# A change to a kernel

A Trainium2 kernel in raw Bass. Each change is traced through the code before it is run; then its result is given, and at the end why.

## The inputs

The reference program's inputs, by name, type and shape:

~~~text
x: float32 [4, 256, 64, 64]
L0_conv_Wq: float32 [32, 256]
L0_conv_Wk: float32 [32, 256]
L0_conv_Wv: float32 [256, 256]
L0_conv_Wo: float32 [256, 256]
L0_conv_gamma: float32 [1]
L1_conv_mag_w: float32 [256, 256]
L1_conv_mag_b: float32 [256]
L1_conv_phase_w: float32 [512, 512]
L1_conv_phase_b: float32 [512]
L1_conv_mag_gamma: float32 [256]
L1_conv_mag_beta: float32 [256]
L1_conv_mag_mean: float32 [256]
L1_conv_mag_var: float32 [256]
L1_conv_phase_gamma: float32 [512]
L1_conv_phase_beta: float32 [512]
L1_conv_phase_mean: float32 [512]
L1_conv_phase_var: float32 [512]
L1_conv_alpha: float32 [1]
~~~

## The kernel

This version passes the check below. Parts that the changes do not touch are left out, as marked.

~~~python
import concourse.bass as bass
from concourse import mybir
from contextlib import ExitStack
B, C, HW = 4, 256, 64 * 64
DQK = 32
CT = C // 128
CH = 512
NCH = HW // CH
MT = HW // 128
SUB = CH // 128
ALL = B * NCH
ROWS, WID = CH // 64, 64
LOWN = CH // 4
SCALE = DQK ** -0.5
EPS = 1e-5
SHIFT = 9.0
EVEN_FIRST = NCH // 2 + 1
UW = C + 1
LEAD = 2
ROUND_X, ROUND_CONV, SCAN, NEGATIVE, QUERIES = 9, 14, 20, 26, 27
DOUBLE = (11, 13, 15, 16, 18, 25)
ND, NK = MT // 2, MT // 2
TURNED = range(NCH // 2, NCH)
RING = 4
RISE = 6
UNITS = [("d", i) for i in range(RISE)]
for i in range(ND - RISE):
    UNITS += [("k", i), ("d", RISE + i)]
UNITS += [("k", k) for k in range(ND - RISE, NK)]
AT = {unit: t for t, unit in enumerate(UNITS)}
EXP_AT = [AT["k", k] - 5 for k in range(NK)]
LOW_AT = [AT["k", k] - (3 if k < ND - RISE else 4) for k in range(NK)]
MAXIMA = [(j, m) for j in range(SUB) for m in range(NCH) if m not in TURNED] + [(j, m) for m in TURNED for j in range(SUB)]
def slot_of(j, m):
    return (m - TURNED[0]) * SUB + j
class Plan:
    def __init__(self, steps, before=None):
        self.numbered, self.number = {}, {}
        for t, tasks in sorted(steps.items()):
            self.numbered[t] = [(len(self.number) + i, task) for i, task in enumerate(tasks)]
            self.number.update({task: n for n, task in self.numbered[t]})
        self.uses = len(self.number) // 2
        assert len(self.number) % 2 == 0
        kind, turns = before or (None, 0)
        self.first = kind.first + turns if kind else 0
        self.start = kind.start + kind.uses * turns if kind else 0
def steps_with_maxima(steps, negmax_after=1):
    left = list(MAXIMA)
    t = 3
    while left:
        for _ in range(2 if t in DOUBLE else 1):
            j, m = left.pop(0)
            assert m not in TURNED or t > LOW_AT[slot_of(j, m)]
            steps.setdefault(t, []).append(("max", j, m))
        t += 1
    steps[t - 1 + negmax_after] = [("negmax",)]
    return steps
FULL = Plan(steps_with_maxima({0: [("kq",), ("u", 0)], 2: [("u", 1)], 5: [("y", 0)], 6: [("y", 1)], 20: [("low", 0)],
                               21: [("low", 1)], 22: [("high", 0)], 24: [("high", 1)]}, negmax_after=2))
LAST = Plan(steps_with_maxima({4: [("y", 0)], 5: [("y", 1)], 20: [("low", 0, 1)], 22: [("high", 0)], 24: [("high", 1)]}),
            before=(FULL, ALL - NCH))
FINAL = Plan({4: [("y", 0)], 5: [("y", 1)], 19: [("low", 0)], 20: [("low", 1)], 21: [("high", 0)], 23: [("high", 1)]},
             before=(LAST, NCH - 1))
TAIL = Plan({0: [("y", 0), ("y", 1), ("low", 0), ("low", 1), ("high", 0), ("high", 1)]}, before=(FINAL, 1))
MAXIMA_BY_KEYS = [(j, m) for m in range(NCH) for j in range(SUB)]
FIRST = [("wu", 0), ("wu", 1)] + [("max",) + jm for jm in MAXIMA_BY_KEYS] + [("negmax",)]
def attention_conv(nc, x, wqk, wv, wo, phase_w, mag_w, params, gamma, alpha, out, q_dram):
    f32, f32r, f16 = mybir.dt.float32, mybir.dt.float32r, mybir.dt.float16
    ALU, ACT, AX = mybir.AluOpType, mybir.ActivationFunctionType, mybir.AxisListType
    ds = bass.ds
    x_v = x.rearrange("b (t p) (k n) -> b k p t n", p=128, n=CH)
    out_v = out.rearrange("b (t p) (k n) -> b k p t n", p=128, n=CH)
    ctx = ExitStack()
    with ctx:
        def sb(name, shape, dt=f32):
            return ctx.enter_context(nc.sbuf_tensor(name, shape, dt))
        def sem(name):
            return ctx.enter_context(nc.semaphore(name))
# ... lines 79 to 81 left out
        ul = ul_flat[:, :].rearrange("p (m n) -> p m n", n=C)
        uh_next_flat, ul_next_flat = sb("uh_next", [128, SUB * UW], f16), sb("ul_next", [128, SUB * C], f16)
        uh_next = uh_next_flat[:, :].rearrange("p (m n) -> p m n", n=UW)
        ul_next = ul_next_flat[:, :].rearrange("p (m n) -> p m n", n=C)
        uh_dram = nc.dram_tensor("uh_scratch", (NCH, 128, SUB * UW), f16, kind="Internal").ap()
        ul_dram = nc.dram_tensor("ul_scratch", (NCH, 128, SUB * C), f16, kind="Internal").ap()
# ... lines 88 to 106 left out
        amax = sb("amax", [128, 2, NCH])
        bnd = sb("bnd", [128, 1 + CT])
# ... lines 109 to 112 left out
        ogain = sb("ogain", [128, B])
        xb, xr = sb("xb", [128, CT, CH]), sb("xr", [128, CT, CH])
        xbh, xbl = sb("xbh", [128, CT, CH], f32r), sb("xbl", [128, CT, CH], f32r)
# ... lines 116 to 126 left out
        low = sb("low", [128, CT, LOWN])
# ... lines 128 to 145 left out
        O = [ctx.enter_context(nc.psum_tensor(f"O{i}", [128, 512], f32)) for i in range(SUB)]
        S = [ctx.enter_context(nc.psum_tensor(f"S{i}", [128, 512], f32)) for i in range(2)]
        M = [ctx.enter_context(nc.psum_tensor(f"M{i}", [128, 512], f32)) for i in range(2)]
        PK = [[O[0], O[1], O[2]], [O[3], S[0], S[1]]]
# ... lines 150 to 152 left out
        xb_loaded, xr_loaded, xs_loaded = sem("xb_loaded"), sem("xr_loaded"), sem("xs_loaded")
        x_hi, x_split = [sem("even_hi"), sem("odd_hi")], [sem("even_split"), sem("odd_split")]
# ... lines 155 to 158 left out
        bound, reduced, sstep, scaled, dstep = sem("bound"), sem("reduced"), sem("sstep"), sem("scaled"), sem("dstep")
# ... lines 160 to 166 left out
        s_filled, probs_ready, lo_ready = sem("s_filled"), sem("probs_ready"), sem("lo_ready")
        slot_probs, slot_low, turn_seen = sem("slot_probs"), sem("slot_low"), sem("turn_seen")
        turned = [sem(f"turned{i}") for i in range(RING)]
        d_weighed, k_weighed, nmax_done, bias_ready = sem("d_weighed"), sem("k_weighed"), sem("nmax_done"), sem("bias_ready")
        pe_started = sem("pe_started")
        u_stored = sem("u_stored")
        u_direct_loaded, u_turned_loaded = sem("u_direct_loaded"), sem("u_turned_loaded")
        o02_out, o13_out, rs_step, on_ready = sem("o02_out"), sem("o13_out"), sem("rs_step"), sem("on_ready")
# ... lines 175 to 179 left out
        FB = (len(FIRST) + 1) // 2, len(FIRST) // 2
        def use(plan, g, n):
            return plan.uses * g + (FB[n % 2] + plan.start - plan.uses * plan.first + n // 2)
        def emptied(eng, plan, g, *tasks):
            for task in tasks:
                n = plan.number[task]
                eng.wait_ge(m_free[n % 2], use(plan, g, n) + 1)
        def kind_of(plan, kind):
            return [task for task in plan.number if task[0] == kind]
        def turns(eng, turn, before_image=None, before_last=None, image_end=None):
            inner = NCH - 1 if image_end else NCH
            with eng.Fori(0, B // 2 - 1) as pair_i:
                for parity in range(2):
                    if before_image:
                        before_image(pair_i * 2 + parity, parity)
                    with eng.Fori(0, inner) as c:
                        turn(pair_i * (2 * NCH) + parity * NCH + c, parity, c, FULL, scans=True)
                    if image_end:
                        image_end(pair_i * (2 * NCH) + parity * NCH + inner, parity, inner, scans=True)
            if before_image:
                before_image(B - 2, 0)
            with eng.Fori(0, inner) as c:
                turn((B - 2) * NCH + c, 0, c, FULL, scans=False)
            if image_end:
                image_end((B - 2) * NCH + inner, 0, inner, scans=False)
            if before_last:
                before_last()
            with eng.Fori(0, NCH - 1) as c:
                turn((B - 1) * NCH + c, 1, c, LAST, scans=False)
            turn(ALL - 1, 1, NCH - 1, FINAL, scans=False)
        HR = ROWS // 2
        def rows(buf, t, r):
            return buf[:, t, :, :].rearrange("p (h two) (w s) -> p two h w s", two=2, s=2)[:, r]
        def spread(buf, t):
            return buf[:, t, :].rearrange("p (h w a) -> p h w a", h=HR, a=1).to_broadcast([128, HR, WID // 2, 2])
        def split_frequencies(eng, ops, plan, g):
            emptied(eng, plan, g, ("y", 1))
            for t in range(CT):
                yp = y[:, t, :, :].rearrange("p r (w s) -> p s r w", s=2)
                ins = ops.tensor_tensor(pair[:, t, :, :], yp[:, 0], yp[:, 1], ALU.add)
            ins.then_inc(pairs_ready, 1)
            eng.wait_ge(pairs_ready, g + 1)
            pp = pair[:, :, :, :].rearrange("p t (h s) w -> p s (t h) w", s=2)
            ops.tensor_tensor(low4[:, :, :, :].rearrange("p t h w -> p (t h) w"), pp[:, 0], pp[:, 1],
                                    ALU.add).then_inc(low4_ready, 1)
            eng.wait_ge(low4_ready, g + 1)
            ops.tensor_tensor(low[:, :, :].rearrange("p t n -> p (t n)"),
                                    low4[:, :, :, :].rearrange("p t h w -> p (t h w)"),
                                    quarter[:, 0:1].to_broadcast([128, CT * LOWN]), ALU.mult).then_inc(low_ready, 1)
            eng.wait_ge(low_ready, g + 1)
            for t in range(CT):
                for r in range(2):
                    ins = ops.tensor_tensor(rows(high, t, r), rows(y, t, r), spread(low, t), ALU.subtract)
            ins.then_inc(high_ready, 1)
        def low_conv_in(eng, ops, g):
            eng.wait_ge(hh_ready, g + 1)
            for t in range(CT):
                for r in (0, HR):
                    ops.tensor_tensor(hl[:, t, 1 + r:1 + r + HR, :], high[:, t, r:r + HR, :],
                                            hh[:, t, 1 + r:1 + r + HR, :].bitcast(f32), ALU.subtract)
            ops.tensor_tensor(hl[:, :, 0, :], high[:, :, ROWS - 1, :], hh[:, :, 0, :].bitcast(f32), ALU.subtract)
            ops.tensor_tensor(ll[:, :, :], low[:, :, :], lh[:, :, :].bitcast(f32), ALU.subtract).then_inc(conv_in, 1)
        block = ctx.enter_context(nc.Block())
        @block.sync
        def _(sp):
# ... lines 245 to 256 left out
            def fetch_q(slot):
                for s in range(3):
                    src = q_dram[slot] if isinstance(slot, int) else q_dram[slot].rearrange("k q n -> (k q) n")
                    sp.dma_start(qraw[s * DQK:(s + 1) * DQK, :], src).then_inc(qraw_loaded, 16)
# ... lines 261 to 277 left out
            sp.dma_start(xr[:, :, :], x_v[B - 1, NCH - 1]).then_inc(xr_loaded, 16)
            def turn_slot(g, k):
                sp.wait_ge(slot_low, NK * g + k + 1)
                sp.wait_ge(k_weighed, NK * g + k + 1)
                sp.sem_inc(turn_seen, 1)
                sp.dma_start_transpose(pt[:, k % RING, :, :], pq[:, k % RING, :, :].rearrange("p v n -> p (v n)"))\
                    .then_inc(turned[k % RING], 16)
            def load_u(m, filled):
                sp.dma_start(uh_flat[:, m * SUB * UW:(m + 1) * SUB * UW], uh_dram[m]).then_inc(filled, 16)
                sp.dma_start(ul_flat[:, m * SUB * C:(m + 1) * SUB * C], ul_dram[m]).then_inc(filled, 16)
            def load_direct_u(g, m):
                sp.wait_ge(d_weighed, ND * g + SUB * (m + 1))
                load_u(m, u_direct_loaded)
            def load_turned_u(g, m):
                sp.wait_ge(k_weighed, NK * g + slot_of(SUB - 1, m) + 1 + RING)
                load_u(m, u_turned_loaded)
            def turn(g, parity, c, plan, scans, ends_image=False):
                slot = c if isinstance(c, int) else ds(c, 1)
                flat = (lambda dram: dram[slot]) if isinstance(c, int) else (lambda dram: dram[slot].rearrange("k q n -> (k q) n"))
                if plan is FULL:
                    sp.wait_ge(x_split[0], EVEN_FIRST + g)
                    gk = (g + 1 + NCH) % ALL
                    sp.dma_start(xb[:, :, :], x_v[ds(gk // NCH, 1), ds(gk % NCH, 1)]).then_inc(xb_loaded, 16)
                    sp.wait_ge(qsave_ready, NCH + g + 1)
                    sp.dma_start(flat(q_dram), qsave[96:128, :]).then_inc(qsave_free, 16)
                turn_slot(g, 0)
                if plan is not FINAL:
                    sp.wait_ge(qst_ready, g + 2)
                    if plan is FULL:
                        sp.wait_ge(qsave_free, 16 * (NCH + g + 2))
                    fetch_q((c + 2) % NCH if isinstance(c, int) else ds((c + 2) % NCH, 1))
                turn_slot(g, 1)
                if plan is FULL:
                    emptied(sp, plan, g, ("u", 1))
                    sp.dma_start(flat(uh_dram), uh_next_flat[:, :]).then_inc(u_stored, 16)
                    sp.dma_start(flat(ul_dram), ul_next_flat[:, :]).then_inc(u_stored, 16)
                sp.wait_ge(out_ready, g + 1)
                gp = (g + (ALL - 2)) % ALL
                sp.dma_start(out_v[ds(gp // NCH, 1), ds(gp % NCH, 1)], z[:, :, :]).then_inc(out_stored, 16)
                turn_slot(g, 2)
                if ends_image:
                    sp.wait_ge(u_stored, 32 * g + 64)
                    sp.sem_inc(turn_seen, 1)
                    load_direct_u(g, 0)
                turn_slot(g, 3)
                emptied(sp, plan, g, ("y", 1))
                if scans:
                    gs = (g + 2 * NCH) % ALL
                    sp.dma_start(xr[:, :, :], x_v[ds(gs // NCH, 1), ds(gs % NCH, 1)]).then_inc(xs_loaded, 16)
                else:
                    sp.dma_start(xr[:, :, :], x_v[ds(g // NCH, 1), ds(g % NCH, 1)]).then_inc(xr_loaded, 16)
                turn_slot(g, 4)
                if ends_image:
                    load_direct_u(g, 1)
                turn_slot(g, 5)
                turn_slot(g, 6)
                if ends_image:
                    load_turned_u(g, TURNED[0])
                turn_slot(g, 7)
                turn_slot(g, 8)
                if ends_image:
                    load_direct_u(g, 2)
                turn_slot(g, 9)
                turn_slot(g, 10)
                if ends_image:
                    load_turned_u(g, TURNED[1])
                turn_slot(g, 11)
                if scans:
                    sp.wait_ge(xs_scanned, g + 2)
                    sp.dma_start(xr[:, :, :], x_v[ds(g // NCH, 1), ds(g % NCH, 1)]).then_inc(xr_loaded, 16)
                turn_slot(g, 12)
                turn_slot(g, 13)
                if ends_image:
                    load_direct_u(g, 3)
                turn_slot(g, 14)
                turn_slot(g, 15)
                if ends_image:
                    load_turned_u(g, TURNED[2])
                    load_turned_u(g, TURNED[3])
            turns(sp, turn, image_end=lambda g, parity, c, scans: turn(g, parity, c, FULL, scans, ends_image=True))
            sp.wait_ge(out_ready, ALL + 1)
            sp.dma_start(out_v[B - 1, NCH - 2], z[:, :, :]).then_inc(out_stored, 16)
            for o in range(CT):
                sp.wait_ge(out_ready, ALL + 2 + o)
                sp.dma_start(out_v[B - 1, NCH - 1][:, o], z[:, o, :]).then_inc(out_stored, 16)
            sp.wait_ge(out_stored, 16 * (ALL + 2 + CT))
            sp.wait_ge(xb_loaded, 16 * (1 + ALL - NCH))
            sp.wait_ge(xs_loaded, 16 * (ALL - 2 * NCH))
            for i in range(RING):
                sp.wait_ge(turned[i], 16 * (1 + NK // RING * ALL))
            sp.wait_ge(u_stored, 32 * (1 + ALL - NCH))
            sp.wait_ge(u_direct_loaded, 16 + 128 * (B - 1))
            sp.wait_ge(u_turned_loaded, 16 + 128 * (B - 1))
# ... lines 371 to 374 left out
        def _(pe):
            def wide(bank, stat, mov, last=None):
                products = [(a, b) for pa, pb in ((0, 0), (0, 1), (1, 0)) for a, b in zip(stat[pa], mov[pb])]
                for i, (a, b) in enumerate(products):
                    ins = nc.tensor.matmul(bank, a, b, start=(i == 0), stop=(i == len(products) - 1))
                return ins
            def project_kq(bank, xs):
                return wide(bank[:, :], [[wkq[v][:, t, :] for t in range(CT)] for v in range(2)],
                            [[xs[v][:, t, :] for t in range(CT)] for v in range(2)])
            def project_u(bank, xs, half_i):
                for m in range(2):
                    px = slice((2 * half_i + m) * 128, (2 * half_i + m + 1) * 128)
                    ins = wide(bank[:, m * C:(m + 1) * C], [[xs[v][:, t, px] for t in range(CT)] for v in range(2)],
                               [[wu[v][:, t, :] for t in range(CT)] for v in range(2)])
                return ins
            def transposed(bank, h):
                for j in range(SUB):
                    ins = nc.tensor.transpose(bank[:, j * 128:(j + 1) * 128], oraw[:, j, h * 128:(h + 1) * 128], ident[:, :])
                return ins
            def low_conv(bank, *tiles):
                for i, o in enumerate(tiles):
                    ins = wide(bank[:, i * LOWN:(i + 1) * LOWN],
                               [[wm[v][:, t, o * 128:(o + 1) * 128] for t in range(CT)] for v in range(2)],
                               [[(lh, ll)[v][:, t, :] for t in range(CT)] for v in range(2)])
                return ins
            def high_conv(bank, oh):
                return wide(bank[:, :], [[wp[v][:, s * CT + t, oh * 128:(oh + 1) * 128] for s in range(2) for t in range(CT)]
                                         for v in range(2)],
                            [[(hh, hl)[v][:, t, 1 - s:1 - s + ROWS, :].rearrange("p r w -> p (r w)")
                              for s in range(2) for t in range(CT)] for v in range(2)])
            def max_scores(bank, j, keys_at):
                return nc.tensor.matmul(bank[:, :], qst[0:96, j * 128:(j + 1) * 128], kst[0:96, keys_at],
                                        start=True, stop=True)
            def negmax_rows(bank):
                for j in range(SUB):
                    ins = nc.tensor.transpose(bank[:, j * 128:(j + 1) * 128],
                                              nmax[:, j:j + 1].to_broadcast([128, 128]), ident[:, :])
                return ins
# ... lines 413 to 423 left out
            def first_max(m, j):
                n = 2 + j
                pe.wait_ge(m_free[n % 2], SUB // 2 * m + n // 2)
                max_scores(M[n % 2], j, ds(m * CH, CH)).then_inc(m_filled[n % 2], 1)
            def first_projections(i, s, xs, with_maxima):
                m = 2 * i + s - 2
# ... lines 430 to 441 left out
            FIRST_X = ((0, (xbh, xbl)), (1, (odd_hi, odd_lo)))
# ... lines 443 to 457 left out
            def scores(g, parity, i):
                if i >= LEAD:
                    pe.wait_ge(probs_ready, ND * g + i - 1)
                at = parity * HW + i * 128
                nc.tensor.matmul(S[i % 2][:, :], kst[:, at:at + 128], qcur[:, :],
                                 start=True, stop=True).then_inc(s_filled, 1)
            def tasks(g, plan, keys_next, t):
                for n, task in plan.numbered.get(t, []):
# ... lines 466 to 490 left out
            def weigh_tile(g, i):
                if i == 0:
                    pe.wait_ge(u_direct_loaded, 128 * (g // NCH) + 16)
                pe.wait_ge(lo_ready, ND * g + i + 1)
                for j in range(SUB):
                    if i == 0:
                        pe.wait_ge((o02_out, o13_out)[j % 2], 2 * g + j // 2 + 1)
                    q = slice(j * 128, (j + 1) * 128)
                    nc.tensor.matmul(O[j][:, 0:UW], ph[:, i % 4, q], uh[:, i, :], start=(i == 0), stop=False)
                    nc.tensor.matmul(O[j][:, 0:C], ph[:, i % 4, q], ul[:, i, :], start=False, stop=False)
                    ins = nc.tensor.matmul(O[j][:, 0:UW], pl[:, i % 4, q], uh[:, i, :], start=False, stop=False)
                ins.then_inc(d_weighed, 1)
# ... lines 503 to 514 left out
            def first_scores(g, parity, plan):
                pe.wait_ge(m_free[1], use(plan, g, 1))
                for t in range(LEAD):
                    scores(g, parity, t)
            def turn(g, parity, c, plan, scans):
                keys_next = pe.snap(((c + (parity * NCH + 1)) // NCH) % 2 * HW) if plan is not FINAL else None
                if plan is FULL:
                    first_scores(g, parity, plan)
                for t, (kind, i) in enumerate(UNITS):
                    if t == 0:
                        tasks(g, plan, keys_next, t)
                    if kind == "d" and i + LEAD < ND:
                        scores(g, parity, i + LEAD)
                    if t > 0:
                        tasks(g, plan, keys_next, t)
                    if t == MT - 1 and plan is LAST:
                        pe.wait_ge(m_free[1], use(plan, g + 1, 1))
                        pe.wait_ge(probs_ready, ND * g + ND)
                        for n in range(LEAD):
                            scores(g + 1, parity, n)
                    if kind == "d":
                        weigh_tile(g, i)
                    else:
                        weigh_slot(g, i)
# ... lines 539 to 551 left out
        def _(act):
# ... lines 553 to 564 left out
            nc.scalar.activation(wm[0][:, :, :], wraw_m, ACT.Copy).then_inc(conv_w_hi, 1)
            def take_projections(i, s, first=False):
                filled = 6 * i + 3 * s
                act.wait_ge(proj_filled, filled + 1)
                nc.scalar.activation(kst[0:96, ds((2 * i + s) * CH, CH)], PK[s][0][0:96, :], ACT.Copy).then_inc(proj_hi, 1)
                act.wait_ge(qsave_free, 16 * (2 * i + s + 1))
                nc.scalar.activation(qsave[96:128, :], PK[s][0][96:128, :], ACT.Copy).then_inc(qsave_ready, 1)
                if first:
                    act.wait_ge(scaled, 1)
                for hf in range(2):
                    act.wait_ge(proj_filled, filled + 2 + hf)
# ... lines 576 to 578 left out
            FIRST_HI = ((0, xbh[:, :, :]), (1, odd_hi))
# ... lines 580 to 587 left out
            with act.Fori(1, NCH // 2 - 1) as i:
                for s, hi in FIRST_HI:
                    take_projections(i, s)
                    nc.scalar.activation(hi, x0[s][:, ds(i + 1, 1)].rearrange("p i t n -> p (i t) n"), ACT.Copy).then_inc(x_hi[s], 1)
            take_projections(NCH // 2 - 1, 0)
            act.wait_ge(xb_loaded, 16)
# ... lines 594 to 598 left out
            def copy_out(g, j):
                act.wait_ge(k_weighed, NK * g + RING - SUB + j + 1)
                act.wait_ge(high_ready, g + 1)
                nc.scalar.activation(oraw[:, j, :], O[j][:, 0:UW], ACT.Copy).then_inc(o02_out, 1)
            def probabilities(g, i):
                act.wait_ge(s_filled, ND * g + i + 1)
                if i >= 4:
                    act.wait_ge(d_weighed, ND * g + i - 3)
                nc.scalar.activation(ph[:, i % 4, :], S[i % 2][:, :], ACT.Exp, scale=SCALE)
                if i >= 2:
                    act.wait_ge(lo_ready, ND * g + i - 1)
                nc.scalar.activation(p32[:, i % 2, :], S[i % 2][:, :], ACT.Exp, scale=SCALE).then_inc(probs_ready, 1)
            def slot_probabilities(g, k):
                if k == 0:
                    act.wait_ge(bias_ready, g + 1)
                act.wait_ge(turned[k % RING], 16 * (NK // RING * g + k // RING + 1))
                bias = nbias[:, k % SUB:k % SUB + 1]
                nc.scalar.activation(pq[:, k % RING, 0, :], saved[:, k, :], ACT.Exp, scale=SCALE, bias=bias)
                nc.scalar.activation(saved[:, k, :], saved[:, k, :], ACT.Exp, scale=SCALE, bias=bias).then_inc(slot_probs, 1)
            def take(bank, task, g, parity, c):
                kind = task[0]
                if kind == "kq":
                    nc.scalar.activation(kst[0:96, ds(c * CH + (1 - parity) * HW, CH)], bank[0:96, :], ACT.Copy).then_inc(k_hi, 1)
                    act.wait_ge(qsave_free, 16 * (NCH + g + 1))
                    nc.scalar.activation(qsave[96:128, :], bank[96:128, :], ACT.Copy).then_inc(qsave_ready, 1)
                elif kind == "u":
                    act.wait_ge(u_stored, 32 * g + 32)
                    nc.scalar.activation(uh_next[:, 2 * task[1]:2 * task[1] + 2, 0:C],
                                         bank[:, :].rearrange("p (m n) -> p m n", n=C),
                                         ACT.Copy, scale=uscale[1 - parity][:, 0:1]).then_inc(u_hi, 1)
            def norm_low(bank, g, tiles, free):
                act.wait_ge(out_ready, g + 1)
                for i, o in enumerate(tiles):
                    ins = nc.scalar.activation(zlow[:, o, :], bank[:, i * LOWN:(i + 1) * LOWN], ACT.Identity,
                                               scale=bnA[:, 0, o:o + 1], bias=bnB[:, 0, o:o + 1])
                ins.then_inc(free, 1)
            def norm_high(bank, g, o, free):
                act.wait_ge(out_stored, 16 * g + 32)
                nc.scalar.activation(z[:, o, :], bank[:, :], ACT.Identity, scale=bnA[:, 1, o:o + 1],
                                     bias=bnB[:, 1, o:o + 1]).then_inc(free, 1)
            def round_conv(g):
                act.wait_ge(high_ready, g + 2)
                nc.scalar.activation(hh[:, :, 1:ROWS + 1, :], high[:, :, :, :], ACT.Copy)
                nc.scalar.activation(hh[:, :, 0, :], high[:, :, ROWS - 1, :], ACT.Copy)
                nc.scalar.activation(lh[:, :, :], low[:, :, :], ACT.Copy).then_inc(hh_ready, 1)
            def turn(g, parity, c, plan, scans):
                if plan is FULL:
                    copy_out(g, 0)
                probabilities(g, 0)
                if plan is not FULL:
                    copy_out(g, 0)
                copy_out(g, 2)
                probabilities(g, 1)
                for t, (unit, i) in enumerate(UNITS):
                    if t > 0 and unit == "d" and i + LEAD < ND:
                        probabilities(g, i + LEAD)
                    for k in range(NK):
                        if EXP_AT[k] == t:
                            slot_probabilities(g, k)
                    for n, task in plan.numbered.get(t, []):
                        bank = M[n % 2]
                        if task[0] in ("kq", "u", "low", "high"):
                            act.wait_ge(m_filled[n % 2], use(plan, g, n) + 1)
                        if task[0] == "low":
                            norm_low(bank, g, task[1:], m_free[n % 2])
                        elif task[0] == "high":
                            norm_high(bank, g, task[1], m_free[n % 2])
                        else:
                            take(bank, task, g, parity, c)
                    if t == 0:
                        probabilities(g, LEAD)
                    if t == 0 and plan is not FINAL:
                        act.wait_ge(m_free[1], use(plan, g, 1))
                        act.wait_ge(qraw_loaded, 16 * 3 * (g + 2))
                        nc.scalar.activation(qst[0:96, :], qraw[0:96, :], ACT.Copy).then_inc(q_hi, 1)
                    if t == ROUND_X and plan is FULL:
                        act.wait_ge(xb_loaded, (g + 2) * 16)
                        nc.scalar.activation(xbh[:, :, :], xb[:, :, :], ACT.Copy).then_inc(x_hi[0], 1)
                    if t == ROUND_CONV:
                        round_conv(g)
            def before_image(image, parity):
                act.wait_ge(scaled, image + 2)
            turns(act, turn, before_image)
            copy_out(ALL, 0)
            copy_out(ALL, 2)
            round_conv(ALL)
            for n, task in TAIL.numbered[0]:
                if task[0] != "y":
                    act.wait_ge(m_filled[n % 2], use(TAIL, ALL, n) + 1)
                    if task[0] == "low":
                        norm_low(M[n % 2], ALL, task[1:], m_free[n % 2])
                    else:
                        norm_high(M[n % 2], ALL, task[1], m_free[n % 2])
        @block.vector
        def _(dve):
            chain = [0]
            def done(ins):
                chain[0] += 1
                ins.then_inc(dstep, 1)
                dve.wait_ge(dstep, chain[0])
            nc.vector.memset(half[:, :, :], -0.5).then_inc(on_ready, 1)
            nc.vector.memset(quarter[:, :], 0.25).then_inc(out_stored, 16)
            nc.vector.memset(uh[:, :, C:C + 1], 1.0).then_inc(qsave_free, 16)
            nc.vector.memset(uh_next[:, :, C:C + 1], 1.0).then_inc(u_stored, 32)
            nc.vector.memset(ogain[:, :], 1.0).then_inc(xs_scanned, 1)
            nc.vector.memset(spare[:, 2:3], 0.0).then_inc(proj_free, 4)
            nc.vector.memset(spare[:, 3:4], 0.0).then_inc(k_weighed, RING)
# ... lines 706 to 711 left out
            nc.vector.tensor_scalar(kst[96:128, :], ident[96:128, 0:1].to_broadcast([32, 2 * HW]), 0.0,
                                    prod[96:128, 0:1], ALU.mult, ALU.add)
            done(nc.vector.tensor_scalar(losel[:, :], ident[:, 96:97], 1.0, None, ALU.subtract))
            dve.wait_ge(w_hi, 4)
            for s in range(4):
                src = slice(DQK, 2 * DQK) if s < 3 else slice(0, DQK)
                cols = slice(s * DQK, (s + 1) * DQK)
                nc.vector.tensor_tensor(wkq[1][:, :, cols], wraw_qk[:, :, src], wkq[0][:, :, cols].bitcast(f32),
                                        ALU.subtract).then_inc(w_split, 1)
            for n in range(CT):
                dve.wait_ge(wu_hi, n + 1)
                nc.vector.tensor_reduce(bnd[:, 1 + n:2 + n], M[n][:, 0:C], AX.X, ALU.max, apply_absolute_value=True)
                nc.vector.tensor_tensor(wu[1][:, n, :], M[n][:, 0:C], wu[0][:, n, :].bitcast(f32),
                                        ALU.subtract).then_inc(m_free[n], 1)
            def scan(at, xs, counted):
                nc.vector.tensor_reduce(at, xs.rearrange("p t n -> p (t n)"), AX.X, ALU.max,
                                        apply_absolute_value=True).then_inc(counted, 1)
            def find_scale(image, parity):
                nc.vector.tensor_reduce(bnd[:, 0:1], amax[:, parity, :], AX.X, ALU.max).then_inc(bound, 1)
                dve.wait_ge(reduced, image + 1)
                nc.vector.tensor_tensor(prod[:, :], bndall[:, 1:2], bndall[:, 2:3], ALU.max).then_inc(sstep, 1)
                dve.wait_ge(sstep, 3 * image + 1)
                nc.vector.tensor_tensor(prod[:, :], prod[:, :], bndall[:, 0:1], ALU.mult).then_inc(sstep, 1)
                dve.wait_ge(sstep, 3 * image + 2)
                nc.vector.tensor_scalar(prod[:, :], prod[:, :], C / 2.0 ** 15, 1e-30, ALU.mult, ALU.max).then_inc(sstep, 1)
                dve.wait_ge(sstep, 3 * image + 3)
                gain = ogain[:, ds(image, 1)]
                nc.vector.tensor_tensor(gain, prod[:, :], gam[:, :], ALU.mult)
                nc.vector.reciprocal(uscale[parity][:, :], prod[:, :]).then_inc(scaled, 1)
            for c in range(NCH):
                dve.wait_ge(x0_loaded[c], 16)
                scan(amax[:, 0, c:c + 1], x0[c % 2][:, c // 2], scanned0)
            dve.wait_ge(par_loaded, 3 * 16)
            dve.wait_ge(scanned0, NCH)
            find_scale(0, 0)
            def take_projection(i, s, step):
                dve.wait_ge(proj_hi, 6 * i + 3 * s + step + 1)
                if step == 0:
                    keys = kst[32:64, ds((2 * i + s) * CH, CH)]
                    nc.vector.tensor_tensor(keys, PK[s][0][32:64, :], keys.bitcast(f32), ALU.subtract).then_inc(proj_free, 1)
                else:
                    tiles = ds((2 * i + s) * SUB + 2 * (step - 1), 2)
                    nc.vector.scalar_tensor_tensor(ul[:, tiles, :], PK[s][step][:, :].rearrange("p (m n) -> p m n", n=C),
                                                   uscale[0][:, 0:1], uh[:, tiles, 0:C], ALU.mult, ALU.subtract)\
                        .then_inc(proj_free, 1)
            def low_q(count):
                dve.wait_ge(q_hi, count)
                nc.vector.tensor_tensor(qst[64:96, :], qraw[64:96, :], qst[64:96, :].bitcast(f32),
                                        ALU.subtract).then_inc(qst_ready, 1)
            def partial_max(bank, j, m, free):
                nc.vector.tensor_reduce(pmax[:, j, ds(m, 1)], bank[:, :], AX.X, ALU.max).then_inc(free, 1)
            def saved_max(bank, j, m, free):
                nc.vector.tensor_scalar(saved[:, slot_of(j, m), :], bank[:, :], 0.0, None, ALU.add, ALU.max,
                                        accum_out=pmax[:, j, m:m + 1]).then_inc(free, 1)
            def maxima(count):
                nc.vector.tensor_reduce(nmax[:, :], pmax[:, :, :], AX.X, ALU.max, negate=True).then_inc(pmax_reduced, 1)
                dve.wait_ge(pmax_reduced, count)
                nc.vector.tensor_scalar(nmax[:, :], nmax[:, :], SHIFT / SCALE, None, ALU.add).then_inc(nmax_ready, 1)
                dve.wait_ge(nmax_ready, count)
                nc.vector.tensor_scalar(nbias[:, :], nmax[:, :], SCALE, None, ALU.mult).then_inc(bias_ready, 1)
            def start_q():
                nc.vector.tensor_copy(qcur[0:96, :], qst[0:96, :].bitcast(f32))
            def finish_q(bank, count, free):
                dve.wait_ge(nhi_ready, count)
                nc.vector.scalar_tensor_tensor(qcur[96:128, :], nhi[96:128, :].bitcast(f32), losel[96:128, 0:1],
                                               bank[96:128, :], ALU.mult, ALU.add).then_inc(free, 1)
            def scan_next(i, s):
                dve.wait_ge(scan_loaded[s], (i + 1) * 16)
                scan(amax[:, 1, ds(2 * i + s, 1)], (xr[:, :, :], scan_odd)[s], scanned)
            def first_max(m, j):
                n = 2 + j
                dve.wait_ge(m_filled[n % 2], SUB // 2 * m + n // 2 + 1)
                if isinstance(m, int) and m in TURNED:
                    saved_max(M[n % 2], j, m, m_free[n % 2])
                else:
                    partial_max(M[n % 2], j, m, m_free[n % 2])
            def first_chunk(i, s):
                for step in range(3):
                    take_projection(i, s, step)
                    for j in ((0, 1), (), (2, 3))[step]:
                        first_max(2 * i + s - 2, j)
# ... lines 793 to 799 left out
            done(nc.vector.tensor_scalar(var[:, :, :], par[:, 4, :, :], EPS, None, ALU.add))
            nc.vector.tensor_scalar(al1[:, :], al1[:, :], 1.0, None, ALU.subtract).then_inc(var_ready, 1)
            with dve.Fori(1, NCH // 2 - 1) as i:
                for s in range(2):
# ... lines 804 to 827 left out
            dve.wait_ge(scanned, NCH)
            def copy_out(g, j):
                dve.wait_ge(k_weighed, NK * g + RING - SUB + j + 1)
                nc.vector.tensor_copy(oraw[:, j, :], O[j][:, 0:UW]).then_inc(o13_out, 1)
            def normalise(g):
                dve.wait_ge(o02_out, 2 * g + 2)
                dve.wait_ge(o13_out, 2 * g + 2)
                nc.vector.reciprocal(rs[:, :], oraw[:, :, C]).then_inc(rs_step, 1)
                dve.wait_ge(rs_step, 2 * g + 1)
                gain = ogain[:, B - 1:B] if isinstance(g, int) else ogain[:, ds((g + (ALL - 1)) % ALL // NCH, 1)]
                nc.vector.tensor_tensor(rs[:, :], rs[:, :], gain.to_broadcast([128, SUB]), ALU.mult).then_inc(rs_step, 1)
                dve.wait_ge(rs_step, 2 * g + 2)
                for j in range(SUB):
                    ins = nc.vector.tensor_scalar(oraw[:, j, 0:C], oraw[:, j, 0:C], rs[:, j:j + 1], None, ALU.mult)
                ins.then_inc(on_ready, 1)
            def low_probabilities(g, i):
                dve.wait_ge(probs_ready, ND * g + i + 1)
                nc.vector.tensor_tensor(pl[:, i % 4, :], p32[:, i % 2, :], ph[:, i % 4, :], ALU.subtract).then_inc(lo_ready, 1)
            def slot_low_probabilities(g, k):
                dve.wait_ge(slot_probs, NK * g + k + 1)
                nc.vector.tensor_tensor(pq[:, k % RING, 1, :], saved[:, k, :], pq[:, k % RING, 0, :],
                                        ALU.subtract).then_inc(slot_low, 1)
            def add_residual(bank, g, h, free):
                if h == 0:
                    dve.wait_ge(xr_loaded, 16 * g + 16)
                    dve.wait_ge(high_ready, g + 1)
                nc.vector.tensor_tensor(y[:, h, :, :].rearrange("p r w -> p (r w)"), bank[:, :], xr[:, h, :],
                                        ALU.add).then_inc(free, 1)
            def negative_parts(plan, g):
                emptied(dve, plan, g, *kind_of(plan, "low"))
                nc.vector.tensor_scalar(zlneg[:, :, :], zlow[:, :, :], 0.0, al1[:, 0:1], ALU.min, ALU.mult)
                emptied(dve, plan, g, *kind_of(plan, "high"))
                nc.vector.tensor_scalar(zneg[:, :, :], z[:, :, :], 0.0, al1[:, 0:1], ALU.min, ALU.mult).then_inc(zneg_ready, 1)
            def take(n, task, g, parity, c, plan):
                kind, bank, free = task[0], M[n % 2], m_free[n % 2]
                if kind == "kq":
                    dve.wait_ge(k_hi, g + 1)
                    dve.wait_ge(qsave_ready, NCH + g + 1)
                    keys = kst[32:64, ds(c * CH + (1 - parity) * HW, CH)]
                    nc.vector.tensor_tensor(keys, bank[32:64, :], keys.bitcast(f32), ALU.subtract).then_inc(free, 1)
                elif kind == "u":
                    dve.wait_ge(u_hi, 2 * g + 1 + task[1])
                    tiles = slice(2 * task[1], 2 * task[1] + 2)
                    nc.vector.scalar_tensor_tensor(ul_next[:, tiles, :], bank[:, :].rearrange("p (m n) -> p m n", n=C),
                                                   uscale[1 - parity][:, 0:1], uh_next[:, tiles, 0:C], ALU.mult, ALU.subtract)\
                        .then_inc(free, 1)
                elif kind in ("y", "max", "negmax"):
                    dve.wait_ge(m_filled[n % 2], use(plan, g, n) + 1)
                    if kind == "y":
                        add_residual(bank, g, task[1], free)
                    elif kind == "max":
                        if task[2] in TURNED:
                            dve.wait_ge(slot_low, NK * g + slot_of(*task[1:]) + 1)
                            saved_max(bank, task[1], task[2], free)
                        else:
                            partial_max(bank, task[1], task[2], free)
                        if task[1:] == MAXIMA[-1]:
                            emptied(dve, plan, g, task)
                            maxima(g + 2)
                    else:
                        nc.vector.tensor_copy(nhi[96:128, :], bank[96:128, :]).then_inc(nhi_ready, 1)
            def finish_chunk(g):
                finish_q(M[1], g + 2, m_free[1])
            def turn(g, parity, c, plan, scans):
                if plan is not FULL:
                    low_probabilities(g, 0)
                copy_out(g, 1)
                copy_out(g, 3)
                if plan is FULL:
                    low_probabilities(g, 0)
                for t in range(MT):
                    if t == MT - 2 and plan is LAST:
                        finish_chunk(g)
                    if t + 1 < MT and UNITS[t + 1][0] == "d":
                        low_probabilities(g, UNITS[t + 1][1])
                    if t == (0 if plan is FULL else 1):
                        normalise(g)
                    if t == 1 and plan is not FINAL:
                        low_q(g + 2)
                    if t == SCAN and scans:
                        dve.wait_ge(xs_loaded, (g + 1) * 16)
                        scan(amax[:, parity, ds(c, 1)], xr[:, :, :], xs_scanned)
                    for n, task in plan.numbered.get(t, []):
                        take(n, task, g, parity, c, plan)
                    for k in range(NK):
                        if LOW_AT[k] == t:
                            slot_low_probabilities(g, k)
                    if t == NEGATIVE:
                        negative_parts(plan, g)
                    if t == QUERIES and plan is not FINAL:
                        dve.wait_ge(s_filled, ND * g + ND)
                        start_q()
                if plan is FULL:
                    finish_chunk(g)
            def before_image(image, parity):
                dve.wait_ge(xs_scanned, image * NCH + 1)
                find_scale(image + 1, 1 - parity)
            turns(dve, turn, before_image)
            copy_out(ALL, 1)
            copy_out(ALL, 3)
            normalise(ALL)
            for n, task in TAIL.numbered[0][:CT]:
                dve.wait_ge(m_filled[n % 2], use(TAIL, ALL, n) + 1)
                add_residual(M[n % 2], ALL, task[1], m_free[n % 2])
            dve.wait_ge(out_ready, ALL + 1)
            split_frequencies(dve, nc.vector, TAIL, ALL)
            low_conv_in(dve, nc.vector, ALL)
            emptied(dve, TAIL, ALL, *kind_of(TAIL, "low"))
            nc.vector.tensor_scalar(zlneg[:, :, :], zlow[:, :, :], 0.0, al1[:, 0:1], ALU.min, ALU.mult).then_inc(zneg_ready, 1)
            dve.wait_ge(zneg_ready, ALL + 1)
            nc.vector.tensor_tensor(zlow[:, :, :], zlow[:, :, :], zlneg[:, :, :], ALU.add).then_inc(prelu_ready, 1)
            for o in range(CT):
                emptied(dve, TAIL, ALL, ("high", o))
                nc.vector.tensor_scalar(zneg[:, o, :], z[:, o, :], 0.0, al1[:, 0:1], ALU.min, ALU.mult).then_inc(zneg_ready, 1)
                dve.wait_ge(zneg_ready, ALL + 2 + o)
# ... lines 943 to 949 left out
        def _(pool):
# ... lines 951 to 955 left out
            def low_x(s, lo, xs, hi, count):
                pool.wait_ge(x_hi[s], count)
                for t in range(CT):
                    for px in (slice(0, CH // 2), slice(CH // 2, CH)):
                        ins = nc.gpsimd.tensor_tensor(lo[:, t, px], xs[:, t, px], hi[:, t, px].bitcast(f32), ALU.subtract)
                ins.then_inc(x_split[s], 1)
            def low_x0(c):
                s = c % 2
                xs = x0[s][:, c // 2] if c < NCH else xb[:, :, :]
                low_x(s, (xbl[:, :, :], odd_lo)[s], xs, (xbh[:, :, :], odd_hi)[s], c // 2 + 1)
            def reduce_bound(image):
                pool.wait_ge(bound, image + 1)
                nc.gpsimd.tensor_tensor(bndspare[:, :], bnd[:, 0:1], bnd[:, 0:1], ALU.add)
                nc.gpsimd.partition_all_reduce(bndall[:, :], bnd[:, :], 128, bass.bass_isa.ReduceOp.max).then_inc(reduced, 1)
            low_x0(0)
            low_x0(1)
# ... lines 972 to 983 left out
            def add_up(g):
# ... lines 985 to 995 left out
                ins.then_inc(out_ready, 1)
            def turn(g, parity, c, plan, scans):
                split_frequencies(pool, nc.gpsimd, plan, g)
                if plan is FULL:
                    low_x(0, xbl, xb, xbh, g + EVEN_FIRST + 1)
                low_conv_in(pool, nc.gpsimd, g)
                add_up(g)
            turns(pool, turn, lambda image, parity: reduce_bound(image + 1))
def kernel(**inputs):
# ... lines 1005 to 1022 left out
    for name, v in laid.items():
        v = np.ascontiguousarray(v)
        arrays[f"in_{name}"] = v
        args.append(nc.dram_tensor(f"in_{name}", v.shape, mybir.dt.from_np(v.dtype), kind="ExternalInput").ap())
    args.append(nc.dram_tensor("out_y", (B, C, HW), mybir.dt.float32, kind="ExternalOutput").ap())
    args.append(nc.dram_tensor("q_scratch", (NCH, DQK, CH), mybir.dt.float32, kind="Internal").ap())
# ... lines 1029 to 1032 left out
~~~

## The check

Each version is built for the chip and then run in the instruction-level simulator with its race detector on. The run must end, and the outputs must be finite and agree with the reference within bounds. A version can fail by a data race, a semaphore race, a deadlock, NaN or inf, wrong values, a read of memory that it has not written, or a refusal by the build. The simulator fills memory that was never written with NaN and refuses most reads of bytes that still belong to an earlier tile. The race detector takes semaphore waits and drains, with what follows from them, as order. Queue order serves between TensorE's matmuls and transposes, except in the row-tile case below; on another engine it does not order a compute instruction's write after an earlier compute instruction's read, whatever the distance. It also counts as data races, when nothing orders them, two engines on one PSUM bank and 32-partition quadrant, reads included; two matmuls from different row tiles of one tiling mode into one bank and quadrant; and two Pool instructions in which different Q7 cores both read or both write the same 16 partitions, the cores being counted from each operand's start partition. A wait on an engine's compute instruction covers its earlier compute instructions. Most reads of SBUF or PSUM bytes last written under another tensor's name are refused, padding included.

## Change 1, to the kernel above

~~~diff
--- before.py
+++ after.py
@@ -17,7 +17,7 @@
 EVEN_FIRST = NCH // 2 + 1
 UW = C + 1
 LEAD = 2
-ROUND_X, ROUND_CONV, SCAN, NEGATIVE, QUERIES = 9, 14, 20, 26, 27
+ROUND_X, ROUND_CONV, SCAN, NEGATIVE, QUERIES, SCALE = 9, 14, 20, 26, 27, 7
 DOUBLE = (11, 13, 15, 16, 18, 25)
 ND, NK = MT // 2, MT // 2
 TURNED = range(NCH // 2, NCH)
@@ -55,7 +55,7 @@
         t += 1
     steps[t - 1 + negmax_after] = [("negmax",)]
     return steps
-FULL = Plan(steps_with_maxima({0: [("kq",), ("u", 0)], 2: [("u", 1)], 5: [("y", 0)], 6: [("y", 1)], 20: [("low", 0)],
+FULL = Plan(steps_with_maxima({0: [("kq",)], 9: [("u", 0)], 10: [("u", 1)], 5: [("y", 0)], 6: [("y", 1)], 20: [("low", 0)],
                                21: [("low", 1)], 22: [("high", 0)], 24: [("high", 1)]}, negmax_after=2))
 LAST = Plan(steps_with_maxima({4: [("y", 0)], 5: [("y", 1)], 20: [("low", 0, 1)], 22: [("high", 0)], 24: [("high", 1)]}),
             before=(FULL, ALL - NCH))
@@ -186,19 +186,23 @@
                 eng.wait_ge(m_free[n % 2], use(plan, g, n) + 1)
         def kind_of(plan, kind):
             return [task for task in plan.number if task[0] == kind]
-        def turns(eng, turn, before_image=None, before_last=None, image_end=None):
-            inner = NCH - 1 if image_end else NCH
+        def turns(eng, turn, before_image=None, before_last=None, image_start=None, image_end=None):
+            begin, inner = (1 if image_start else 0), (NCH - 1 if image_end else NCH)
             with eng.Fori(0, B // 2 - 1) as pair_i:
                 for parity in range(2):
                     if before_image:
                         before_image(pair_i * 2 + parity, parity)
-                    with eng.Fori(0, inner) as c:
+                    if image_start:
+                        image_start(pair_i * 2 + parity, pair_i * (2 * NCH) + parity * NCH, parity, scans=True)
+                    with eng.Fori(begin, inner) as c:
                         turn(pair_i * (2 * NCH) + parity * NCH + c, parity, c, FULL, scans=True)
                     if image_end:
                         image_end(pair_i * (2 * NCH) + parity * NCH + inner, parity, inner, scans=True)
             if before_image:
                 before_image(B - 2, 0)
-            with eng.Fori(0, inner) as c:
+            if image_start:
+                image_start(B - 2, (B - 2) * NCH, 0, scans=False)
+            with eng.Fori(begin, inner) as c:
                 turn((B - 2) * NCH + c, 0, c, FULL, scans=False)
             if image_end:
                 image_end((B - 2) * NCH + inner, 0, inner, scans=False)
@@ -307,18 +311,10 @@
                         sp.wait_ge(qsave_free, 16 * (NCH + g + 2))
                     fetch_q((c + 2) % NCH if isinstance(c, int) else ds((c + 2) % NCH, 1))
                 turn_slot(g, 1)
-                if plan is FULL:
-                    emptied(sp, plan, g, ("u", 1))
-                    sp.dma_start(flat(uh_dram), uh_next_flat[:, :]).then_inc(u_stored, 16)
-                    sp.dma_start(flat(ul_dram), ul_next_flat[:, :]).then_inc(u_stored, 16)
                 sp.wait_ge(out_ready, g + 1)
                 gp = (g + (ALL - 2)) % ALL
                 sp.dma_start(out_v[ds(gp // NCH, 1), ds(gp % NCH, 1)], z[:, :, :]).then_inc(out_stored, 16)
                 turn_slot(g, 2)
-                if ends_image:
-                    sp.wait_ge(u_stored, 32 * g + 64)
-                    sp.sem_inc(turn_seen, 1)
-                    load_direct_u(g, 0)
                 turn_slot(g, 3)
                 emptied(sp, plan, g, ("y", 1))
                 if scans:
@@ -327,10 +323,15 @@
                 else:
                     sp.dma_start(xr[:, :, :], x_v[ds(g // NCH, 1), ds(g % NCH, 1)]).then_inc(xr_loaded, 16)
                 turn_slot(g, 4)
+                turn_slot(g, 5)
+                if plan is FULL:
+                    emptied(sp, plan, g, ("u", 1))
+                    sp.dma_start(flat(uh_dram), uh_next_flat[:, :]).then_inc(u_stored, 16)
+                    sp.dma_start(flat(ul_dram), ul_next_flat[:, :]).then_inc(u_stored, 16)
+                turn_slot(g, 6)
                 if ends_image:
+                    load_direct_u(g, 0)
                     load_direct_u(g, 1)
-                turn_slot(g, 5)
-                turn_slot(g, 6)
                 if ends_image:
                     load_turned_u(g, TURNED[0])
                 turn_slot(g, 7)
@@ -353,6 +354,8 @@
                 turn_slot(g, 15)
                 if ends_image:
                     load_turned_u(g, TURNED[2])
+                    sp.wait_ge(u_stored, 32 * g + 64)
+                    sp.sem_inc(turn_seen, 1)
                     load_turned_u(g, TURNED[3])
             turns(sp, turn, image_end=lambda g, parity, c, scans: turn(g, parity, c, FULL, scans, ends_image=True))
             sp.wait_ge(out_ready, ALL + 1)
@@ -622,7 +625,9 @@
                     act.wait_ge(qsave_free, 16 * (NCH + g + 1))
                     nc.scalar.activation(qsave[96:128, :], bank[96:128, :], ACT.Copy).then_inc(qsave_ready, 1)
                 elif kind == "u":
-                    act.wait_ge(u_stored, 32 * g + 32)
+                    if task[1] == 0:
+                        act.wait_ge(scaled, g // NCH + 2)
+                        act.wait_ge(u_stored, 32 * g + 32)
                     nc.scalar.activation(uh_next[:, 2 * task[1]:2 * task[1] + 2, 0:C],
                                          bank[:, :].rearrange("p (m n) -> p m n", n=C),
                                          ACT.Copy, scale=uscale[1 - parity][:, 0:1]).then_inc(u_hi, 1)
@@ -676,9 +681,7 @@
                         nc.scalar.activation(xbh[:, :, :], xb[:, :, :], ACT.Copy).then_inc(x_hi[0], 1)
                     if t == ROUND_CONV:
                         round_conv(g)
-            def before_image(image, parity):
-                act.wait_ge(scaled, image + 2)
-            turns(act, turn, before_image)
+            turns(act, turn)
             copy_out(ALL, 0)
             copy_out(ALL, 2)
             round_conv(ALL)
@@ -726,8 +729,9 @@
             def scan(at, xs, counted):
                 nc.vector.tensor_reduce(at, xs.rearrange("p t n -> p (t n)"), AX.X, ALU.max,
                                         apply_absolute_value=True).then_inc(counted, 1)
+            def bound_x(parity):
+                nc.vector.tensor_reduce(bnd[:, 0:1], amax[:, parity, :], AX.X, ALU.max).then_inc(bound, 1)
             def find_scale(image, parity):
-                nc.vector.tensor_reduce(bnd[:, 0:1], amax[:, parity, :], AX.X, ALU.max).then_inc(bound, 1)
                 dve.wait_ge(reduced, image + 1)
                 nc.vector.tensor_tensor(prod[:, :], bndall[:, 1:2], bndall[:, 2:3], ALU.max).then_inc(sstep, 1)
                 dve.wait_ge(sstep, 3 * image + 1)
@@ -743,6 +747,7 @@
                 scan(amax[:, 0, c:c + 1], x0[c % 2][:, c // 2], scanned0)
             dve.wait_ge(par_loaded, 3 * 16)
             dve.wait_ge(scanned0, NCH)
+            bound_x(0)
             find_scale(0, 0)
             def take_projection(i, s, step):
                 dve.wait_ge(proj_hi, 6 * i + 3 * s + step + 1)
@@ -888,7 +893,7 @@
                         nc.vector.tensor_copy(nhi[96:128, :], bank[96:128, :]).then_inc(nhi_ready, 1)
             def finish_chunk(g):
                 finish_q(M[1], g + 2, m_free[1])
-            def turn(g, parity, c, plan, scans):
+            def turn(g, parity, c, plan, scans, scale_of=None):
                 if plan is not FULL:
                     low_probabilities(g, 0)
                 copy_out(g, 1)
@@ -904,6 +909,8 @@
                         normalise(g)
                     if t == 1 and plan is not FINAL:
                         low_q(g + 2)
+                    if t == SCALE and scale_of is not None:
+                        find_scale(scale_of + 1, 1 - parity)
                     if t == SCAN and scans:
                         dve.wait_ge(xs_loaded, (g + 1) * 16)
                         scan(amax[:, parity, ds(c, 1)], xr[:, :, :], xs_scanned)
@@ -921,8 +928,9 @@
                     finish_chunk(g)
             def before_image(image, parity):
                 dve.wait_ge(xs_scanned, image * NCH + 1)
-                find_scale(image + 1, 1 - parity)
-            turns(dve, turn, before_image)
+                bound_x(1 - parity)
+            turns(dve, turn, before_image,
+                  image_start=lambda image, g, parity, scans: turn(g, parity, 0, FULL, scans, scale_of=image))
             copy_out(ALL, 1)
             copy_out(ALL, 3)
             normalise(ALL)
~~~

### Trace

1. Hunks in order.
   - The tuple gains the name `SCALE` = 7.
   - `FULL` moves `("u", 0)` from t=0 to 9 and `("u", 1)` from t=2 to 10, so M bank numbers shift.
   - `turns` gains `image_start` and a `begin` of 1.
   - SP: the stores of `uh_next`/`ul_next` move to after slot 5. `load_direct_u(g, 0)` moves to after slot 6. The `u_stored` wait moves to just before `load_turned_u(g, TURNED[3])`.
   - ACT: the `scaled` wait moves into task u0, and the `u_stored` wait now covers u0 only.
   - DVE: `find_scale` is split into `bound_x` and the rest. The rest runs at `t == SCALE` of an image's first turn.

2. The name `SCALE`. Does a later line restore it? The file has `SCALE = DQK ** -0.5` above `LEAD = 2`, and the changed tuple line stands below that. The final module value is therefore 7, not 0.1768. The uses are `ACT.Exp, scale=SCALE`, `SHIFT / SCALE` and the `nbias` multiply by `SCALE`. The exponent becomes 7(s - max) + 9 instead of 0.1768(s - max) + 9. Its peak is still about e^9 = 8103, inside f16, and the row sum stays positive. The result is finite, but the softmax is nearly 40 times sharper. Wrong values follow if the run reaches the comparison.

3. Numbering of FULL.
   - Before: kq 0, u0 1, u1 2, max 3 and 4, y0 5, max 6, y1 7, max 8, then 9, 10, 11, 12 for t=7..10.
   - After: kq 0, max 1 (t=3), max 2 (t=4), y0 3, max 4, y1 5, max 6, max 7 (t=7), max 8 (t=8), u0 9, max 10, u1 11, max 12.
   - From t=11 numbers start at 13 in both. The total and its evenness are unchanged, so `use` and the starts of LAST, FINAL and TAIL hold.
   - u0 and u1 both land in M[1]. The 16-step order is the same on PE, ACT and DVE, because all walk `plan.numbered`.

4. Inputs of the moved projections. `project_u(bank, xs, half_i)` reads `xs[v][:, t, px]`. The body of PE `tasks` is left out, so its own waits are unseen. In the steady turns only `xbh` (ACT, `x_hi[0]`) and `xbl` (Pool, `low_x(0, xbl, xb, xbh, ...)`) are produced from the next chunk, each as a single buffer. The other pair, `odd_hi`/`odd_lo`, gets no chunk of x in `turn`. The u projections must therefore read xbh and xbl.

5. Who overwrites xbh, and when? ACT at `t == ROUND_X` = 9 waits `xb_loaded, (g + 2) * 16` and writes `xbh[:, :, :]` with the next chunk. Does that wait imply that PE has finished u1? SP issues that load after `x_split[0] >= EVEN_FIRST + g`, near the turn's start, so it does not.

6. The ACT walk for g=0.
   - At t=0 it takes kq, after `m_filled[0]`.
   - At t=9 it does `probabilities(0, 9)`, the slot exponential for k=4 (AT 14 minus 5), and then u0 after `m_filled[1] >= use(FULL, 0, 9) + 1`. Then comes ROUND_X.
   - Its wait for u1's fill, `use(FULL, 0, 11) + 1`, comes only at t=10, after the overwrite is issued.
   - Before the change u1 was taken at t=2, and its m_filled wait ordered the xbh read before the write at t=9. That cover is gone.

7. Can another wait order the pair?
   - PE's u1 on M[1] needs M[1] emptied of u0. DVE empties it after `u_hi`, which ACT's u0 copy increments before the xbh write. This places u1 after the u0 copy, not before or after the xbh write.
   - The ACT waits at t=9 before the write are `s_filled` for direct tile 9, `d_weighed >= 6` for ph reuse, `lo_ready`, `turned` for the ring, `m_filled`, `scaled` and `u_stored` for u0, and the `xb_loaded` of step 5. PE issues `scores(0, 9)` for s_filled at t=7 (d6 gives scores 8) or t=9 (d7 gives scores 9), both before its t=10 tasks. None covers u1.
   - In the other direction, a hidden PE wait on the new `x_hi` or `x_split` at u1 would only make the projection read the wrong chunk. The diff adds no such wait on PE.
   The ACT write of xbh and the PE read for u1 are unordered.

8. The same for xbl. Pool in `turn` waits `emptied(("y", 1))` (t=6), then `x_hi[0] >= g + EVEN_FIRST + 1`, and writes xbl. x_hi comes from the t=9 write, so u1's xbl reads are unordered with it as well. u0's reads are covered, since ACT waited for u0's fill before incrementing x_hi.

9. Is there a deadlock before that? DVE's `before_image` does `bound_x`. Pool's `reduce_bound(image + 1)` waits `bound >= image + 2` (two after image 0's entry) and increments `reduced`. At t=7 `find_scale(image + 1, ...)` waits `reduced >= image + 2`. ACT's u0 at t=9 waits `scaled >= g // NCH + 2`, which that t=7 call meets. No cycle appears.

10. Is `uscale[1 - parity]` overwritten at t=7 under a reader? The previous image read the other parity's tile, and the readers from two images back have passed many waits. This closes.

11. DRAM scratch. Do direct loads precede their stores? At image end g=7, SP waits `emptied(("u", 1))` after slot 5. u1 follows ACT's u0, which waited `u_stored >= 32*7 + 32` = 256, i.e. the initial 32 plus 32 for each of seven turns. Chunks 0..6 have therefore landed before `load_direct_u(g, 0)`. Chunk 7 is guarded by `u_stored >= 32 * g + 64` before `load_turned_u(g, TURNED[3])`. This closes.

12. `uh_next` reuse. u0 waits for the previous stores, and u1 follows u0 on ACT under the same wait. DVE's `ul_next` write waits on `u_hi`. This closes.

13. Weighing. Two faults stand. The SCALE shadowing gives finite wrong values and appears only at the comparison. The ACT overwrite of xbh at t=9 against PE's u1 read at t=10 occurs in the first steady turn on every schedule, with Pool's xbl write beside it. The race detector should meet that first. The forecast is a data race, with wrong values as the second possibility.

Verdict before the run: it fails with a data race (chance of passing: 2 in 100).

### Result

The version failed with a data race.

~~~text
RaceCondition: Single-core race (core 0)
READ(xbh) without proper synchronization with prior op WRITE(xbh) which is Activation instruction #87, but this READ is only synchronized with Activation instructions through #86.
Prior Instruction I-5445 : ACT Activation wait:S[xb_loaded]>=R[Activation_tmp_5442] out=[dt.float32r@xbh_set:[[1024, 128], [1, 1024]]] in=[dt.float32@xb_set:[[1024, 128], [1, 1024]], 0, 1, 0] func=ActivationFunctionType.Copy  update:S[even_hi]++1
Current Instruction I-1799 :  PE Matmult wait:S[even_split]>=R[PE_tmp_1524] out=[dt.float32@M1_set:[[512, 128], [1, 256]]] in=[dt.float32r@wu0_set:[[512, 128], [1, 256]], dt.float32r@xbh_set+256:[[1024, 128], [1, 128]]] start_tensor_calc=True stop_tensor_calc=False tile_size=(128, 128) tile_position=(0, 0) 
~~~

## Trying a fix

Steps 5 to 7 found it: the PE read at `xbh_set+256` into M1 is u1; Activation #87 is the `ROUND_X` write. It must follow u1's `m_filled` wait at t=10. Step 2's `SCALE` and `normalise`'s integer test, which gives g=16 `ogain` column 3, need mending.

~~~diff
--- before.py
+++ after.py
@@ -18,5 +18,5 @@
 UW = C + 1
 LEAD = 2
-ROUND_X, ROUND_CONV, SCAN, NEGATIVE, QUERIES, SCALE = 9, 14, 20, 26, 27, 7
+ROUND_X, ROUND_CONV, SCAN, NEGATIVE, QUERIES, FIND_SCALE = 10, 14, 20, 26, 27, 7
 DOUBLE = (11, 13, 15, 16, 18, 25)
 ND, NK = MT // 2, MT // 2
@@ -840,5 +840,6 @@
                 nc.vector.reciprocal(rs[:, :], oraw[:, :, C]).then_inc(rs_step, 1)
                 dve.wait_ge(rs_step, 2 * g + 1)
-                gain = ogain[:, B - 1:B] if isinstance(g, int) else ogain[:, ds((g + (ALL - 1)) % ALL // NCH, 1)]
+                image = (g + (ALL - 1)) % ALL // NCH
+                gain = ogain[:, image:image + 1] if isinstance(g, int) else ogain[:, ds(image, 1)]
                 nc.vector.tensor_tensor(rs[:, :], rs[:, :], gain.to_broadcast([128, SUB]), ALU.mult).then_inc(rs_step, 1)
                 dve.wait_ge(rs_step, 2 * g + 2)
@@ -910,5 +911,5 @@
                     if t == 1 and plan is not FINAL:
                         low_q(g + 2)
-                    if t == SCALE and scale_of is not None:
+                    if t == FIND_SCALE and scale_of is not None:
                         find_scale(scale_of + 1, 1 - parity)
                     if t == SCAN and scans:
~~~

At t=10 ACT takes u1 before rounding x, so its `m_filled` wait orders both the `xbh` write and, through `x_hi[0]`, Pool's `xbl` write after u1's reads. The exponent scale is 32 ** -0.5 again, and g=16 reads column 1 while 31 and 32 still read 3. Semaphore counts stay as they were. The remaining risk is a left-out PE wait or a scratch ordering that the first race hid; the printed waits show no cycle. Chance of passing: 85 in 100.

The patched version passed the check.

The run confirms that the race is gone and the values agree; no chip ran it. The patch cures the fault and keeps every part of the change, but `xbh` is rounded one step later, at t=10. Moving u0 and u1 to 8 and 9 with `ROUND_X` left at 9 would likely also serve (not run). The `SCALE` and `gain` hunks were not tested alone.

## Why change 1 failed

The deciding rule, from the message and the check, is that a write and a read of the same bytes on two engines need an order made by semaphore waits or drains. In the starting kernel, `ACT` took u1 at t=2, so its `m_filled` wait covered the read before t=9. The Trainium skill's architecture overview calls unsynchronised concurrent access a real hazard, so a chip could project the wrong chunk (not run).

The trace in hindsight. Steps 6 and 7 decided it. The message settles step 4's inference that the u projection reads `xbh`, which rested on the left-out `tasks`.

Step 3 miscounts in "The 16-step order": `UNITS` has `MT` = 32 steps, which changes nothing in its conclusion. Step 13 is false in "Two faults stand". A third stands: `image_start(B - 2, (B - 2) * NCH, 0, scans=False)` passes the Python integer 16, so `normalise` takes `ogain[:, B - 1:B]`. The right column is (16 + 31) % 32 // 8 = 1. This would likely give wrong values (not run by itself).

The patched version has neither extra fault: it names the step `FIND_SCALE` and computes the column for integers too. The `xbl` race of step 8 is likely, not named by the message, and also cured there.

To carry over. When a task that reads a single buffer moves to a later step, find the step that refills the buffer and check that a wait, or a chain of waits through other engines, orders the refill after that task's last read. When a loop trip is peeled, check every `isinstance(g, int)` branch for the integer it now receives.
